# A change to a kernel

A Trainium2 kernel in raw Bass. Each change is traced through the code before it is run; then its result is given, and at the end why.

## The inputs

From the reference program:

~~~python
kernel_name = 'mk_gnn_ffn_d4_gnn_r16_c83fb4'
~~~

The reference program's inputs, by name, type and shape:

~~~text
x: float32 [3125, 256]
src: int32 [50000]
dst: int32 [50000]
edge_attr_256: float32 [50000, 256]
L0_gnn_W: float32 [256, 256]
L0_gnn_b: float32 [256]
L0_ffn_Wr: float32 [256, 8]
L0_ffn_W1s: float32 [256, 1024]
L0_ffn_b1s: float32 [1024]
L0_ffn_W2s: float32 [1024, 256]
L0_ffn_b2s: float32 [256]
L0_ffn_W1p: float32 [8, 256, 1024]
L0_ffn_b1p: float32 [8, 1024]
L0_ffn_W2p: float32 [8, 1024, 256]
L0_ffn_b2p: float32 [8, 256]
L1_gnn_W1: float32 [256, 512]
L1_gnn_b1: float32 [512]
L1_gnn_bn_gamma: float32 [512]
L1_gnn_bn_beta: float32 [512]
L1_gnn_W2: float32 [512, 256]
L1_gnn_b2: float32 [256]
L1_gnn_ln_w: float32 [256]
L1_gnn_ln_b: float32 [256]
L1_gnn_gn_w: float32 [256]
L1_gnn_gn_b: float32 [256]
L1_gnn_gn_ms: float32 [256]
L1_ffn_router_w: float32 [32, 256]
L1_ffn_router_b: float32 [32]
L1_ffn_W1: float32 [32, 256, 64]
L1_ffn_b1: float32 [32, 64]
L1_ffn_W2: float32 [32, 64, 256]
L1_ffn_b2: float32 [32, 256]
L2_gnn_W_s: float32 [256, 256]
L2_gnn_W_t: float32 [256, 256]
L2_gnn_W_attn: float32 [1, 256]
L2_gnn_W_fc: float32 [256, 256]
L2_gnn_b_fc: float32 [256]
L2_ffn_gate_w: float32 [256, 16]
L2_ffn_gate_b: float32 [16]
L2_ffn_w1: float32 [16, 256, 512]
L2_ffn_b1: float32 [16, 512]
L2_ffn_w2: float32 [16, 512, 256]
L2_ffn_b2: float32 [16, 256]
L2_ffn_gamma: float32 [256]
L2_ffn_beta: float32 [256]
L3_gnn_W: float32 [256, 256]
L3_gnn_attn_l: float32 [4, 64]
L3_gnn_attn_r: float32 [4, 64]
L3_ffn_W_fx: float32 [256, 512]
L3_ffn_b_fx: float32 [512]
L3_ffn_W_x: float32 [256, 512]
L3_ffn_b_x: float32 [512]
L3_ffn_W_slice: float32 [64, 64]
L3_ffn_b_slice: float32 [64]
L3_ffn_W_q: float32 [64, 64]
L3_ffn_W_k: float32 [64, 64]
L3_ffn_W_v: float32 [64, 64]
L3_ffn_W_out: float32 [512, 256]
L3_ffn_b_out: float32 [256]
L3_ffn_temperature: float32 [1, 8, 1, 1]
~~~

## The kernel

This version passes the check below. Parts that the changes do not touch are left out, as marked.

~~~python
from contextlib import ExitStack
import numpy as np
import concourse.bass as bass
import concourse.mybir as mybir
F32 = mybir.dt.float32
I32 = mybir.dt.int32
U32 = mybir.dt.uint32
BF16 = mybir.dt.bfloat16
F16 = mybir.dt.float16
ALU = mybir.AluOpType
ACT = mybir.ActivationFunctionType
AXX = mybir.AxisListType.X
ENG = mybir.EngineType
N = 3125
D = 256
T = 25
PT = 125
NE = 50000
EC = 391
NTE = 415
EP = 416
BIG = 1.0e30
EPS = 1e-5
class Mark:
    def __init__(self, sem, base, total, step):
        self.sem, self.base, self.total, self.step = sem, base, total, step
        self.raised = 0
    def n(self, count):
        assert 0 < count <= self.total, (count, self.total)
        return self.sem, self.base + count * self.step
# ... lines 31 to 34 left out
    def up(self):
        self.raised += 1
        assert self.raised <= self.total, self.total
        return self.sem, self.step
class Ring:
    def __init__(self, marks):
        self.marks = marks
    def up(self, k):
        return self.marks[k % len(self.marks)].up
    def n(self, k):
        return self.marks[k % len(self.marks)].n(k // len(self.marks) + 1)
class Own:
    def __init__(self, sem):
        self.sem, self.count = sem, 0
    @property
    def up(self):
        self.count += 1
        return self.sem, 1
# ... lines 53 to 55 left out
class Kit:
    def __init__(self, nc, ctx, a, out):
        self.nc, self.ctx, self.a, self.out = nc, ctx, a, out
        self.n_sems = 0
        self.spare = {"sig": [], "dma": [], "gather": []}
        self.open = []
        self.every = []
        self.bank = [ctx.enter_context(nc.psum_tensor(f"bank{i}", [128, 512], F32)) for i in range(8)]
        self.met = self.semaphore("met")
        self.own_v = Own(self.semaphore("own_v"))
        self.own_a = Own(self.semaphore("own_a"))
# ... lines 67 to 71 left out
        self.ident = self.cst[:, 0:128]
        self.tri = self.cst[:, 128:256]
        self.ones = self.cst[:, 256:384]
        self.iota = self.cst[:, 384:512]
# ... lines 76 to 79 left out
        self.idxD = sb("idxD", [128, EP], I32)
        self.eidD = sb("eidD", [128, EP], I32)
        self.locD = sb("locD", [128, EP])
# ... lines 83 to 90 left out
        self.wiD = sb("wiD", [128, EP], I32)
        self.wiS = sb("wiS", [128, EP], I32)
        self.eaB = sb("eaB", [128, D])
        self.dis = sb("dis", [128, T])
# ... lines 95 to 97 left out
        self.rs = sb("rs", [128, T])
        self.wb = sb("wb", [128, D])
        self.w_size, self.g_size = 32768, 6144
        self.big = sb("big", [128, self.w_size])
        self.small = sb("small", [128, self.g_size])
        self.w_at = self.g_at = 0
# ... lines 104 to 109 stand in the diff
        self.eaS = self.dram("eaS", [128 * (EP + T) + EC, D])
        self.ytabs = [self.dram(f"ytab{i}", [n * 128, D]) for i, n in enumerate((56, 56, 64))]
    def sb(self, name, shape, dt=F32):
        return self.ctx.enter_context(self.nc.sbuf_tensor(name, shape, dt))
    def dram(self, name, shape, dt=F32):
        return self.nc.dram_tensor(name, shape, dt, kind="Internal").ap()
    def semaphore(self, name):
        self.n_sems += 1
        return self.ctx.enter_context(self.nc.semaphore(f"{name}_{self.n_sems}"))
# ... lines 119 to 124 left out
    def g(self, cols, dt=F32):
        o = self.g_at
        self.g_at += cols
        assert self.g_at <= self.g_size, self.g_at
        x = self.small[:, o:o + cols]
        return x if dt is F32 else x.bitcast(dt)
    def mark(self, total, step=1, keep=False, kind="sig"):
        spare = self.spare[kind]
        phys = spare.pop(0) if spare and not keep else [self.semaphore(kind), 0]
        m = Mark(phys[0], phys[1], total, step)
        phys[1] += total * step
        if not keep:
            self.open.append((kind, phys))
        self.every.append(m)
        return m
    def dma(self, total=1, keep=False, kind="dma"):
        return self.mark(total, 16, keep, kind)
    def ring(self, slots, total, kind="dma", keep=False):
        return Ring([self.dma((total - r + slots - 1) // slots, keep, kind) for r in range(min(slots, total))])
# ... lines 144 to 148 left out
        at = self.loads[self.n_loads % len(self.loads)]
# ... lines 150 to 162 left out
        _, vals = self.nc.values_load_multi_w_load_instructions(
            ap, engines=(etype,), min_val=0, max_val=hi,
            skip_runtime_bounds_check_because="tile numbers are sums of comparisons, bounded by the shapes")
# ... lines 166 to 171 left out
def row_index(ix, k):
    return bass.IndirectOffsetOnAxis(ap=ix[:, k:k + 1], axis=0)
class Offsets:
    def __init__(self, K, etype, table, hi, length=EP):
        self.K, self.etype, self.table, self.hi, self.length = K, etype, table, hi, length
    def at(self, k):
        if k % 16 == 0:
            self.vals = self.K.values(self.etype, self.table[0:1, k:min(k + 16, self.length)], self.hi)
        return self.vals[k % 16]
def ln_tile(K, v, t, src, last=None):
# ... lines 182 to 184 left out
class LnStats:
    def __init__(self, K, fresh=False):
        self.K = K
        self.var, self.root = (K.mark(1) if fresh else None), K.mark(1)
    def scalar(self, a):
        K = self.K
# ... lines 191 to 194 left out
    def vector(self, v):
        K = self.K
        v.wait_ge(*self.root.n(1))
        v.reciprocal(K.rs[0:PT, :], K.sd[0:PT, :]).then_inc(*K.own_v.up)
        v.wait_ge(*K.own_v.all)
def ln_apply(K, v, t, o, src=None):
    return v.tensor_scalar(o, K.xt(t) if src is None else src, K.mv[0:PT, 2 * t:2 * t + 1], K.rs[0:PT, t:t + 1],
                           ALU.subtract, ALU.mult)
class Group:
    def __init__(self, K, n, C, TP, wt, al, slot, row):
        self.K, self.n, self.C, self.TP, self.wt, self.slot, self.row = K, n, C, TP, wt, slot, row
        self.oh = al((n * C + 1) // 2, BF16)
        self.sc = al(n * C)
        self.tot, self.pre, self.nt, self.tbe, self.off, self.cnt = (al(32) for _ in range(6))
        self.ci = al(32, I32)
        self.acc, self.tmp, self.pf, self.kf = (al(C) for _ in range(4))
        self.ki, self.pi = al(C, I32), al(C, I32)
        self.totals, self.sums, self.rows = K.mark(1), K.mark(1), K.mark(1)
    def vector(self, v, val):
        K, n, C, TP, own = self.K, self.n, self.C, self.TP, self.K.own_v
        oh, sc, tot, pre, nt, tbe, off, cnt, ci = self.oh, self.sc, self.tot, self.pre, self.nt, self.tbe, self.off, self.cnt, self.ci
        acc, tmp, pf, kf, ki, pi, wt = self.acc, self.tmp, self.pf, self.kf, self.ki, self.pi, self.wt
# ... lines 217 to 220 left out
        v.tensor_tensor(ohv, val.unsqueeze(1).broadcast_to([PT, n, C]), K.iota[0:PT, 0:n].unsqueeze(2).broadcast_to([PT, n, C]),
                        ALU.is_equal).then_inc(*own.up)
# ... lines 223 to 256 left out
        v.tensor_reduce(acc[0:PT, :], sc[0:PT, 0:n * C].rearrange("p (i c) -> p c i", c=C), AXX, ALU.add).then_inc(*own.up)
        v.wait_ge(*own.all)
        v.tensor_scalar(acc[0:PT, :], acc[0:PT, :], -1.0, None, ALU.add).then_inc(*own.up)
        v.wait_ge(*own.all)
        v.tensor_copy(self.slot, acc[0:PT, :]).then_inc(*own.up)
# ... lines 262 to 271 left out
        v.tensor_copy(self.row, tmp[0:PT, :]).then_inc(*self.rows.up)
# ... lines 273 to 288 left out
    def tensor(self, p):
        K, n, b = self.K, self.n, self.K.bank[7]
        p.wait_ge(*self.totals.n(1))
        p.matmul(b[:, 0:n], K.tri[0:PT, :], self.tot[0:PT, 0:n], start=True, stop=True)
        p.matmul(b[:, 64:64 + n], K.ones[0:PT, :], self.tot[0:PT, 0:n], start=True, stop=True).then_inc(*self.sums.up)
class Rank:
    def __init__(self, K, oh, sc, x, al):
        self.K, self.oh, self.sc, self.x = K, oh, sc, x
        self.kf, self.wf, self.lf, self.t1, self.acc = (al(EC) for _ in range(5))
        self.w16 = al((EC + 1) // 2, F16)[:, 0:EC]
        self.i1, self.slot, self.ki, self.pi = (al(EC, I32) for _ in range(4))
        self.kk, self.pf = al(EC), al(EC)
        self.tot, self.pre, self.cnt, self.nt, self.tbe, self.off, self.ends = (al(32) for _ in range(7))
        self.ci = al(32, I32)
        self.totals, self.sums = K.mark(1, keep=True), K.mark(1, keep=True)
# ... lines 304 to 306 left out
        own = self.K.own_v
# ... lines 308 to 328 left out
    def total(self, v):
        ends = self.sc[:, 0:T * EC].rearrange("p (i c) -> p i c", c=EC)[:, :, EC - 1]
        return v.tensor_copy(self.tot[:, 0:T], ends)
    def tensor(self, p):
        b = self.K.bank[7]
        p.wait_ge(*self.totals.n(1))
        p.matmul(b[:, 0:T], self.K.tri, self.tot[:, 0:T], start=True, stop=True)
        p.matmul(b[:, 64:64 + T], self.K.ones, self.tot[:, 0:T], start=True, stop=True).then_inc(*self.sums.up)
    def starts(self, v):
        own, b = self.K.own_v, self.K.bank[7]
# ... lines 339 to 357 left out
    def place(self, v, i, at):
        return v.scalar_tensor_tensor(out=self.x[:, at * EC:(at + 1) * EC], in0=self.sc[:, i * EC:(i + 1) * EC], scalar=self.off[:, i:i + 1],
                                      in1=self.ohw(i), op0=ALU.add, op1=ALU.mult)
    def slots(self, v):
        own = self.K.own_v
        v.wait_ge(*own.all)
        v.tensor_scalar(self.acc, self.acc, -1.0, None, ALU.add).then_inc(*own.up)
        v.wait_ge(*own.all)
        v.tensor_copy(self.slot, self.acc).then_inc(*own.up)
# ... lines 367 to 376 left out
        K = self.K
# ... lines 378 to 380 left out
class Sort:
    NP = 255
    NS = EC - NP
    def __init__(self, K):
        self.K = K
# ... lines 386 to 389 left out
        self.oh, self.sc = W((T * EC + 1) // 2, F16), W((T * EC + 1) // 2, F16)
        self.x = W(T * EC)
        self.at = K.w_at
        self.rank = Rank(K, self.oh, self.sc, self.x, W)
# ... lines 394 to 397 left out
        self.acc = self.x[:, 0:T * D]
# ... lines 399 to 404 left out
        self.xn, self.xT = [g(D) for _ in range(2)], [g(256) for _ in range(2)]
        self.raw, self.rawf, self.sum, self.sumI, self.locI = g(EP, I32), g(EP), W(EP), W(EP, I32), W(EP, I32)
        self.stats = LnStats(K, fresh=True)
        self.ini_d, self.preset = K.dma(), K.mark(1)
        self.keyed, self.oneh, self.deg = K.mark(1), K.mark(EC), K.mark(EC)
        self.place, self.placed = K.mark(self.NP), K.mark(self.NP)
# ... lines 411 to 416 stand in the diff
        K, a = self.K, self.K.a
        load(s, self.t_dst, self.dI, a["dst"])
        load(s, self.t_src, self.sI, a["src"])
        load(s, self.t_cst, K.cst[:, :], a["cst"])
        load(s, self.t_eps, K.epsT[:, :], a["eps"])
        load(s, self.t_lane, K.lane[:, :], a["lane"])
        load(s, self.t_tokf, K.tokf[:, :], a["tokf"])
        s.wait_ge(*self.preset.n(1))
        s.dma_start(K.recd.rearrange("(p k) f -> p (k f)", p=128), self.zero).then_inc(*self.ini_d.up)
        load(s, self.t_x, K.X[:, :].rearrange("p (t d) -> p t d", d=D), tiles(a["x"]))
        load(s, self.t_w, self.wmat, a["L0_W"])
        load(s, self.t_b, K.wb[:, :], a["L0_b"])
    def sync_tables(self, s, edges):
# ... lines 430 to 436 stand in the diff
            s.wait_ge(*self.sent.n(c))
        s.dma_start(self.raw, K.recd.rearrange("(p k) f -> p (k f)", p=128)).then_inc(*self.got.up)
        for t in range(T - 4, T):
            s.wait_ge(*self.tab.n(t))
    def vector(self, v, edges):
        K, own, r = self.K, self.K.own_v, self.rank
# ... lines 443 to 467 left out
        v.tensor_reduce(r.acc, self.x[:, 0:T * EC].rearrange("p (i c) -> p c i", c=EC), AXX, ALU.add).then_inc(*own.up)
        r.slots(v)
        v.tensor_copy(self.rowD, r.t1).then_inc(*self.rows.up)
# ... lines 471 to 473 left out
        for c in range(EC):
            if c >= 6:
                v.wait_ge(*self.deg.n(c - 5))
            v.tensor_scalar(self.ohl[c % 6][:, 0:PT], self.iota16[:, 0:PT], r.lf[:, c:c + 1], None, ALU.is_equal).then_inc(*self.oneh.up)
# ... lines 478 to 487 left out
                v.wait_ge(*self.t_lane)
            if c >= 20 and c % 14 == 6 and (c - 20) // 14 < T:
                t = (c - 20) // 14
                ln_tile(K, v, t, K.xt(t), self.stats.var if t == T - 1 else None)
        self.stats.vector(v)
# ... lines 493 to 498 stand in the diff
            if e >= 4:
                v.wait_ge(*self.placed.n(e - 3))
            v.tensor_scalar(self.ptile[e % 4], self.iota16, r.kk[:, c:c + 1], None, ALU.is_equal)
            v.tensor_scalar(self.pl[e % 4][0], self.iota16[:, 0:128], r.pf[:, c:c + 1], self.lo[:, c:c + 1], ALU.is_equal, ALU.mult)
            v.tensor_scalar(self.pl[e % 4][1], self.iota16[:, 0:128], r.pf[:, c:c + 1], self.hi[:, c:c + 1],
                            ALU.is_equal, ALU.mult).then_inc(*self.place.up)
# ... lines 505 to 515 left out
        v.tensor_scalar(K.wiD[:, :], K.wtD[:, :], 256.0, None, ALU.mult)
# ... lines 517 to 520 left out
        v.wait_ge(*self.got.n(1))
# ... lines 522 to 525 left out
        v.tensor_scalar(K.idxD[:, :], self.sumI, 7, None, ALU.logical_shift_right)
        v.tensor_scalar(self.locI, self.sumI, 127, None, ALU.bitwise_and).then_inc(*own.up)
        v.wait_ge(*own.all)
        v.tensor_scalar(K.locD[:, :], self.locI, -1.0, None, ALU.add)
    def tensor(self, p):
        K = self.K
        p.wait_ge(*self.t_cst)
        self.rank.tensor(p)
        windows = self.oh[:, 0:T * EC].rearrange("p (i c) -> p i c", c=EC)
        for c in range(EC):
            p.wait_ge(*self.oneh.n(c + 1))
            p.matmul(K.bank[6][0:PT, 0:T], self.ohl[c % 6][:, 0:PT], windows[:, :, c], start=(c == 0), stop=(c == EC - 1)).then_inc(*self.deg.up)
        p.wait_ge(*self.t_w)
        for e in range(self.NP):
# ... lines 540 to 543 left out
            if e % 10 == 7 and e // 10 < T:
# ... lines 545 to 548 left out
                p.transpose(K.bank[2 + t % 2][:, 0:PT], self.xn[t % 2][0:PT, 0:128], K.ident[0:PT, 0:PT])
                p.transpose(K.bank[2 + t % 2][:, 128:128 + PT], self.xn[t % 2][0:PT, 128:256], K.ident[0:PT, 0:PT]).then_inc(*self.flipped.up)
            if e % 10 == 2 and 1 <= e // 10 <= T:
                t = e // 10 - 1
                p.wait_ge(*self.turned.n(t + 1))
                if t >= 2:
                    p.wait_ge(*self.stored.n(t - 1))
# ... lines 556 to 579 stand in the diff
        g.wait_ge(*self.ini_d.n(1))
        for c in range(self.NS):
            if c >= 4:
                g.wait_ge(*self.sent.n(c - 4))
            if 3 <= c < 64:
                g.wait_ge(*self.deg.n(6 * (c - 2)))
            elif c >= 64:
                g.wait_ge(*self.placed.n((3 * (c - 62)) // 2))
            g.indirect_dma_start(out=K.recd, out_offset=bass.IndirectOffsetOnAxis(ap=self.rowD[:, c:c + 1], axis=0),
                                 in_=self.codeI[:, c:c + 1], in_offset=None).then_inc(*self.sent.up(c))
class SourceSort:
    def __init__(self, K, sort):
        self.K, self.sort = K, sort
        self.rank = Rank(K, sort.oh, sort.sc, sort.x[:, T * D:T * D + 2 * EC], K.W)
        self.ini = K.W(EP, I32)
        self.ini_s, self.preset, self.rows = K.dma(keep=True), K.mark(1, keep=True), K.mark(1, keep=True)
        self.of = K.W(EC)
    def sync(self, s):
        K = self.K
        s.wait_ge(*self.preset.n(1))
        s.dma_start(K.recs[0:128 * EP, :].rearrange("(p k) f -> p (k f)", p=128), self.ini).then_inc(*self.ini_s.up)
        s.wait_ge(*self.ini_s.n(1))
    def vector(self, v, step):
        K, own, r = self.K, self.K.own_v, self.rank
        if step == 8:
            v.memset(self.ini, 0).then_inc(*self.preset.up)
        if step == 12:
            r.windows(v, self.sort.sI)
        if step == 20:
            v.tensor_copy(self.of, self.sort.dI).then_inc(*own.up)
# ... lines 610 to 625 left out
        if 120 <= step < 120 + 2 * T:
# ... lines 627 to 630 left out
            elif i == 0:
                v.tensor_copy(r.acc, x).then_inc(*own.up)
            else:
                v.tensor_tensor(r.acc, r.acc, x, ALU.add).then_inc(*own.up)
        if step == 180:
# ... lines 636 to 639 left out
            v.scalar_tensor_tensor(out=K.rowS[:, :], in0=r.wf, scalar=r.kf[:, 0:1], in1=r.t1, op0=ALU.mult, op1=ALU.add).then_inc(*self.rows.up)
# ... lines 641 to 645 left out
    def tensor(self, p, step):
        if step == 92:
            self.rank.tensor(p)
class SourceScatter:
    def __init__(self, K, sort):
        self.K, self.sort = K, sort
        self.sent = K.ring(4, EC, "gather", keep=True)
        self.done = 0
    def gpsimd(self, g, count):
        K = self.K
        if self.done == 0 and count:
            g.wait_ge(*self.sort.rows.n(1))
            g.wait_ge(*self.sort.ini_s.n(1))
        for c in range(self.done, min(self.done + count, EC)):
            if c >= 4:
                g.wait_ge(*self.sent.n(c - 4))
            g.indirect_dma_start(out=K.recs, out_offset=bass.IndirectOffsetOnAxis(ap=K.rowS[:, c:c + 1], axis=0),
                                 in_=K.pkS[:, c:c + 1], in_offset=None).then_inc(*self.sent.up(c))
# ... lines 664 to 667 left out
class EdgeRows:
    NB = 5
    REST = 128 * EP
    def __init__(self, K, sort):
        self.K, self.sort = K, sort
# ... lines 673 to 679 left out
        self.got = K.ring(self.NB, EC, keep=True)
        self.put = K.ring(self.NB, EC, "gather", keep=True)
        self.g_done = self.s_done = 0
    def vector(self, v):
        K, own, r = self.K, self.K.own_v, self.sort.rank
# ... lines 685 to 702 left out
        v.scalar_tensor_tensor(out=self.rowE[:, :], in0=self.padf, scalar=self.fill, in1=r.acc, op0=ALU.mult, op1=ALU.add).then_inc(*self.indexed.up)
# ... lines 704 to 709 left out
    def blanks(self, g):
        K = self.K
        g.wait_ge(*self.indexed.n(1))
        g.wait_ge(*self.last.n(1))
        for i in range(T):
            if i >= 4:
                g.wait_ge(*self.blank.n(i - 4))
            g.indirect_dma_start(out=K.eaS, out_offset=bass.IndirectOffsetOnAxis(ap=self.gapI[:, i:i + 1], axis=0),
                                 in_=self.zero, in_offset=None).then_inc(*self.blank.up(i))
    def gpsimd(self, g, count):
        K = self.K
        for c in range(self.g_done, min(self.g_done + count, EC)):
            g.wait_ge(*self.got.n(c))
            g.indirect_dma_start(out=K.eaS, out_offset=bass.IndirectOffsetOnAxis(ap=self.rowE[:, c:c + 1], axis=0),
                                 in_=self.buf[c % self.NB], in_offset=None).then_inc(*self.put.up(c))
            self.g_done = c + 1
    def sync(self, s, count):
        K = self.K
        for c in range(self.s_done, min(self.s_done + count, EC)):
            n = min(128, NE - 128 * c)
            if c == 0:
                s.wait_ge(*self.indexed.n(1))
            if c >= self.NB:
                s.wait_ge(*self.put.n(c - self.NB))
            s.dma_start(self.buf[c % self.NB][0:n, :], K.a["ea"][128 * c:128 * c + n, :]).then_inc(*self.got.up(c))
            self.s_done = c + 1
# ... lines 736 to 740 left out
class Project:
    def __init__(self, K, n_stores, fresh=False):
        self.K = K
        self.stats = LnStats(K, fresh)
        self.xn = [K.g(D) for _ in range(2)]
        self.xT = [K.g(2 * 128) for _ in range(2)]
        self.normed, self.flipped, self.turned = K.mark(T), K.mark(T), K.mark(T)
        self.product, self.stored = K.mark(T), K.mark(n_stores)
# ... lines 749 to 752 left out
    def transpose(self, p, t):
        K = self.K
# ... lines 755 to 758 left out
        p.transpose(K.bank[t % 2][:, 128:128 + PT], self.xn[t % 2][0:PT, 128:256], K.ident[0:PT, 0:PT]).then_inc(*self.flipped.up)
    def turn(self, a, t):
        a.wait_ge(*self.flipped.n(t + 1))
        if t >= 2:
            a.wait_ge(*self.product.n(t - 1))
        a.activation(pair(self.xT[t % 2], PT), pair(self.K.bank[t % 2], PT), ACT.Copy).then_inc(*self.turned.up)
    def multiply(self, p, t, mats, width):
# ... lines 766 to 769 left out
        m.then_inc(*self.product.up)
def pair(ap, rows):
    return ap[:, 0:256].rearrange("p (c n) -> p c n", c=2)[:, :, 0:rows]
def tiles(ap):
    return ap.rearrange("(t p) d -> p t d", p=PT)
class EdgeSum:
    RG, RO, LAG = 8, 4, 3
    def __init__(self, K, acc, edge_rows=None, beside=None):
        self.K, self.acc, self.edge_rows, self.beside = K, acc, edge_rows, beside
        self.gb = [K.g(D) for _ in range(self.RG)]
        self.oh = [K.g(128) for _ in range(self.RO)]
        self.got = K.ring(self.RG, NTE, "gather")
        self.oneh, self.summed, self.added = K.mark(NTE), K.mark(NTE), K.mark(NTE)
        if edge_rows:
            self.ea = [K.g(D) for _ in range(6)]
            self.ea_in = K.ring(6, NTE)
            self.mixed, self.message = K.mark(NTE), K.mark(NTE)
    def gpsimd(self, g):
        K = self.K
        for k in range(NTE):
            if k >= self.RG:
                g.wait_ge(*self.summed.n(k - self.RG + 1))
            g.indirect_dma_start(out=self.gb[k % self.RG], out_offset=None, in_=K.tabA, in_offset=row_index(K.idxD, k)).then_inc(*self.got.up(k))
    def sync(self, s):
        if self.beside:
            self.beside.sync(s)
        if self.edge_rows:
            for k in range(NTE):
                if k >= 6:
                    s.wait_ge(*self.mixed.n(k - 5))
                s.dma_start(self.ea[k % 6], self.K.eaS[k * 128:(k + 1) * 128, :]).then_inc(*self.ea_in.up(k))
    def vector(self, v):
        K, acc = self.K, self.acc
        at = Offsets(K, ENG.DVE, K.wiD, 24 * 256)
        for i in range(1, NTE + self.LAG):
            if i <= NTE:
                k = i - 1
                if k >= self.RO:
                    v.wait_ge(*self.summed.n(k - self.RO + 1))
                v.tensor_scalar(self.oh[k % self.RO][:, 0:PT], K.iota[:, 0:PT], K.locD[:, k:k + 1], None, ALU.is_equal).then_inc(*self.oneh.up)
                if self.edge_rows:
                    gb = self.gb[k % self.RG]
                    v.wait_ge(*self.got.n(k))
                    v.wait_ge(*self.ea_in.n(k))
                    v.tensor_tensor(gb, gb, self.ea[k % 6], ALU.add).then_inc(*self.mixed.up)
            if i >= self.LAG:
                k = i - self.LAG
                rows = acc[0:PT, bass.ds(at.at(k), D)]
                v.wait_ge(*self.summed.n(k + 1))
                if k:
                    v.wait_ge(*self.added.n(k))
                v.tensor_tensor(rows, rows, K.bank[k % 4][0:PT, 0:D], ALU.add).then_inc(*self.added.up)
            if self.beside:
                self.beside.vector(v, i)
        v.wait_ge(*self.added.all)
    def scalar(self, a):
        if self.edge_rows:
            for k in range(NTE):
                gb = self.gb[k % self.RG]
                a.wait_ge(*self.mixed.n(k + 1))
                a.activation(gb, gb, ACT.Relu).then_inc(*self.message.up)
    def tensor(self, p):
        for k in range(NTE):
            p.wait_ge(*self.oneh.n(k + 1))
            if self.edge_rows:
                p.wait_ge(*self.message.n(k + 1))
            else:
                p.wait_ge(*self.got.n(k))
            if k >= 4:
                p.wait_ge(*self.added.n(k - 3))
# ... lines 840 to 845 stand in the diff
    def vector(self, v):
        K, own = self.K, self.K.own_v
        v.wait_ge(*self.t_b)
        for t in range(T):
            at = self.acc[0:PT, t * D:(t + 1) * D]
            v.scalar_tensor_tensor(out=at, in0=at, scalar=K.dis[0:PT, t:t + 1], in1=K.wb[0:PT, :], op0=ALU.mult, op1=ALU.add).then_inc(*own.up)
# ... lines 852 to 855 left out
class Moe:
    def __init__(self, K, layer, E, top, F, NT, key, router, rbias, ecols, shared=False, post=None, side=None):
        self.K, self.layer, self.E, self.top, self.F, self.NT, self.ecols, self.shared = K, layer, E, top, F, NT, ecols, shared
# ... lines 859 to 861 left out
        C = self.C
        K.w_at, K.g_at = 0, 0
# ... lines 864 to 889 left out
        if shared:
# ... lines 891 to 893 left out
            self.out2, self.added = K.mark(T), K.mark(T)
        self.normed, self.flipped, self.turned = K.mark(T), K.mark(T), K.mark(T)
        self.logits = K.mark(T)
        self.x_out = K.ring(4, T)
        K.close()
        K.g_at = kept[1]
# ... lines 900 to 907 left out
        K.g_at = kept[1]
# ... lines 909 to 916 left out
        self.rows_in = K.ring(self.RX, NT, "gather")
        self.w_in = K.ring(self.RW, NT)
# ... lines 919 to 921 left out
        self.y_out = K.ring(self.RY2, NT)
        K.close()
        K.w_at, K.g_at = (0 if top == 2 else kept[0]), kept[1]
# ... lines 925 to 942 left out
        K, a, E = self.K, self.K.a, self.E
# ... lines 944 to 964 left out
    def scores_vector(self, v):
        K, E = self.K, self.E
# ... lines 967 to 969 left out
        for i in range(T + 3):
# ... lines 971 to 975 left out
            if i >= 3 and self.shared:
# ... lines 977 to 979 left out
                v.tensor_tensor(self.ysh[0:PT, :], K.bank[5][0:PT, 0:D], K.wb[0:PT, :], ALU.add).then_inc(*self.added.up)
                v.wait_ge(*self.added.n(t + 1))
# ... lines 982 to 986 left out
        K, E, own = self.K, self.E, self.K.own_v
# ... lines 988 to 1002 left out
    def scores_flip(self, p, t):
        K = self.K
# ... lines 1005 to 1008 left out
        p.transpose(K.bank[t % 2][:, 128:128 + PT], self.xn[t % 4][0:PT, 128:256], K.ident[0:PT, 0:PT]).then_inc(*self.flipped.up)
    def scores_tensor(self, p):
        K, E, F = self.K, self.E, self.F
# ... lines 1012 to 1015 left out
        for t in range(T + 1):
# ... lines 1017 to 1035 left out
            if t >= 1 and self.shared:
# ... lines 1037 to 1039 left out
                if u:
                    p.wait_ge(*self.added.n(u))
# ... lines 1042 to 1045 left out
    def scores_scalar(self, a):
        K = self.K
# ... lines 1048 to 1050 left out
        for i in range(T + 1):
            if i >= 1 and self.shared:
                self.scores_gelu(a, i - 1, 0)
            if i < T:
# ... lines 1055 to 1057 left out
                a.activation(pair(self.xT[i % 2], PT), pair(K.bank[i % 2], PT), ACT.Copy).then_inc(*self.turned.up)
                a.wait_ge(*self.normed.n(i + 1))
                a.dma_start(K.tabA[i * PT:(i + 1) * PT, :], self.xn[i % 4][0:PT, :]).then_inc(*self.x_out.up(i))
# ... lines 1061 to 1072 left out
    def group_vector(self, v):
        K, own, top, E = self.K, self.K.own_v, self.top, self.E
# ... lines 1075 to 1080 left out
        v.tensor_copy(self.iota16, K.iota).then_inc(*own.up)
# ... lines 1082 to 1091 left out
        for c in range(self.C):
# ... lines 1093 to 1097 left out
            v.tensor_scalar(ohk[0:PT, 64:128], self.iota16[0:PT, 0:64], kf[0:PT, c:c + 1], K.tokf[:, 0:1],
                            ALU.is_equal, ALU.mult).then_inc(*self.placed.up)
# ... lines 1100 to 1124 left out
    def expert_gpsimd(self, g):
        K = self.K
        for k in range(self.NT):
            if k >= self.RX:
                g.wait_ge(*self.e_flip.n(k - self.RX + 1))
            g.indirect_dma_start(out=self.xg[k % self.RX], out_offset=None, in_=K.tabA, in_offset=row_index(self.tix, k)).then_inc(*self.rows_in.up(k))
# ... lines 1131 to 1136 left out
    def expert_vector(self, v):
        K, NT, nh, hc, nch = self.K, self.NT, self.nh, self.hc, self.nch
        at = Offsets(K, ENG.DVE, self.wi2, (self.E - 1) * nch, 64)
        v.wait_ge(*self.t_b1)
        for i in range(NT + self.LS):
            if i < NT:
# ... lines 1143 to 1145 left out
                v.tensor_copy(self.bsel[i % self.RB][0:hc, 0:nch], self.b1[0:hc, bass.ds(off, nch)]).then_inc(*self.e_bias.up)
# ... lines 1147 to 1155 left out
        K, NT, nh, nch, hc, F = self.K, self.NT, self.nh, self.nch, self.hc, self.F
        at = Offsets(K, ENG.PE, self.wiB, (self.E - 1) * self.w2, 64)
# ... lines 1158 to 1195 left out
        K, NT, nh, hc = self.K, self.NT, self.nh, self.hc
        at = Offsets(K, ENG.Activation, self.wi1, (self.E - 1) * self.ecols, 64)
# ... lines 1198 to 1225 left out
    def combine_gpsimd(self, g):
        K = self.K
        for c in range(self.C):
            if c >= self.RY:
                g.wait_ge(*self.c_row.n(c - self.RY + 1))
            g.indirect_dma_start(out=self.yr[c % self.RY], out_offset=None, in_=K.ytabs[self.layer],
                                 in_offset=row_index(self.si, c)).then_inc(*self.y_in.up(c))
    def combine_vector(self, v):
        K, own, E, top = self.K, self.K.own_v, self.E, self.top
# ... lines 1235 to 1270 left out
        K, own = self.K, self.K.own_v
# ... lines 1272 to 1280 left out
        K, own = self.K, self.K.own_v
# ... lines 1282 to 1303 left out
        K = self.K
# ... lines 1305 to 1310 left out
    def combine_tensor(self, p):
        K, E = self.K, self.E
# ... lines 1313 to 1325 left out
    def combine_scalar(self, a):
        K, E = self.K, self.E
# ... lines 1328 to 1337 left out
        K = self.K
# ... lines 1339 to 1367 left out
    def vector(self, v):
        self.scores_vector(v)
        self.K.meet(v, "v")
        self.group_vector(v)
        self.K.meet(v, "v")
        self.expert_vector(v)
        self.K.meet(v, "v")
        self.combine_vector(v)
        self.K.meet(v, "v")
# ... lines 1377 to 1385 left out
    def tensor(self, p):
        self.scores_tensor(p)
        self.K.meet(p, "p")
        self.group_tensor(p)
        self.K.meet(p, "p")
        self.expert_tensor(p)
        self.K.meet(p, "p")
        self.combine_tensor(p)
        self.K.meet(p, "p")
# ... lines 1395 to 1409 left out
class SideWork:
    def __init__(self, edges, edge_count, source, source_count):
        self.edges, self.edge_count, self.source, self.source_count = edges, edge_count, source, source_count
    def gpsimd(self, g, i):
        if self.edges:
            self.edges.gpsimd(g, self.edge_count[i])
        self.source.gpsimd(g, self.source_count[i])
    def sync(self, s, i):
        if self.edges:
            self.edges.sync(s, self.edge_count[i])
class L1Table:
    def __init__(self, K):
        K.w_at = K.g_at = 0
        self.acc, self.h1, self.h2 = K.W(T * D), K.W(4 * N), K.W(2 * N)
class L1Mlp:
    CHUNKS = [(i * 500, min(500, N - i * 500)) for i in range(7)]
    def __init__(self, K, tab, source):
        self.K, self.tab, self.source = K, tab, source
        g = K.g
        K.g_at = 0
# ... lines 1430 to 1442 left out
        self.part, self.total = K.mark(2), K.mark(2)
        self.var2, self.root2, self.scale2, self.final = K.mark(2), K.mark(2), K.mark(1), K.mark(1)
        self.back, self.out = K.mark(T), K.mark(T)
    def sync(self, s):
        a = self.K.a
        load(s, self.t_w1, self.w1, a["L1_w1"])
        load(s, self.t_w2, self.w2, a["L1_w2"])
        load(s, self.t_vec, self.vec, a["L1_vec"])
# ... lines 1451 to 1461 left out
    def tensor(self, p):
        K, acc = self.K, self.tab.acc
# ... lines 1464 to 1499 left out
        K = self.K
# ... lines 1501 to 1526 left out
        K, own = self.K, self.K.own_v
# ... lines 1528 to 1612 left out
class L2Project(Project):
    def __init__(self, K, source):
        self.source = source
        W, g = K.W, K.g
        K.w_at = K.g_at = 0
        self.ps, self.pt, self.acc = W(T * DP, BF16), W(T * DP, BF16), W(T * D)
# ... lines 1619 to 1631 left out
        self.part = [K.mark(2 * T) for _ in range(3)]
        self.got, self.tab = K.dma(), K.ring(4, T)
    def parts(self, t, i):
        return self.prj[2 * (t % 5) + i][0:PT, :], (self.ps, self.pt)[i][0:PT, t * 2 * DP:t * 2 * DP + 3 * DL]
    def gpsimd(self, g):
        for t in range(T):
            if t:
                g.wait_ge(*self.product.n(t))
            self.source.gpsimd(g, 3)
        self.source.gpsimd(g, EC)
    def sync(self, s):
        K, a = self.K, self.K.a
# ... lines 1644 to 1655 left out
        K, own = self.K, self.K.own_v
# ... lines 1657 to 1724 left out
def split_sum(K, p, z, ohT, tab, at, row, identB):
    rows = row.bitcast(BF16)
# ... lines 1727 to 1731 left out
class L2Max:
    def __init__(self, K, proj):
        self.K, self.pr = K, proj
        g = K.g
        K.w_at, K.g_at = proj.w_end, 0
        self.gb = [g(DP) for _ in range(8)]
        self.oh = [g(128) for _ in range(8)]
# ... lines 1739 to 1743 left out
        self.got = K.ring(8, NTE, "gather")
# ... lines 1745 to 1747 left out
    def sync(self, s):
        K, ps = self.K, self.pr.ps
        for t in range(T):
            if t >= 4:
                s.wait_ge(*self.sources.n(t - 4))
            s.dma_start(K.tabB[t * PT:(t + 1) * PT, 0:DP], ps[0:PT, t * 2 * DP:(t + 1) * 2 * DP].bitcast(F32)).then_inc(*self.sources.up(t))
        for t in range(T - 4, T):
            s.wait_ge(*self.sources.n(t))
    def gpsimd(self, g):
        K = self.K
        for k in range(NTE):
            if k >= 8:
                g.wait_ge(*self.z.n(k - 7))
            g.indirect_dma_start(out=self.gb[k % 8], out_offset=None, in_=K.tabT, in_offset=row_index(K.idxS, k)).then_inc(*self.got.up(k))
    def vector(self, v):
        K, pr = self.K, self.pr
# ... lines 1764 to 1793 left out
        K, pr = self.K, self.pr
# ... lines 1795 to 1815 left out
        K, pr = self.K, self.pr
        at = Offsets(K, ENG.PE, pr.wi2[0], 24 * 2 * DP)
# ... lines 1818 to 1841 left out
class L2Combine:
    def __init__(self, K, proj):
        self.K, self.pr = K, proj
        g = K.g
        K.w_at, K.g_at = proj.w_end, 0
# ... lines 1847 to 1850 left out
        self.scale, self.shift = g(32), g(32)
# ... lines 1852 to 1855 left out
    def gpsimd(self, g):
        g.memset(self.pr.acc[0:PT, :], 0.0).then_inc(*self.cleared.up)
        g.wait_ge(*self.cleared.n(1))
    def vector(self, v):
        K, pr, own = self.K, self.pr, self.K.own_v
# ... lines 1861 to 1896 left out
        K, pr = self.K, self.pr
# ... lines 1898 to 1911 left out
    def sync(self, s):
        for t in range(T):
            s.wait_ge(*self.filled.n(t + 1))
            s.dma_start(self.K.tabB[t * PT:(t + 1) * PT, DP:DP + D + 1], self.row[t % 4][0:PT, :]).then_inc(*self.out.up(t))
        for t in range(T - 4, T):
            s.wait_ge(*self.out.n(t))
class L2Sum:
    RB = 12
    def __init__(self, K, proj):
        self.K, self.pr = K, proj
        g = K.g
        K.w_at, K.g_at = proj.w_end, 0
        free = proj.ps.bitcast(F32)
        self.gb = [free[:, i * (DP + D + 1):(i + 1) * (DP + D + 1)] for i in range(self.RB)]
        self.oh = [g(128) for _ in range(7)]
        self.ohT = [g(64, BF16) for _ in range(3)]
        self.oh2 = [g(128) for _ in range(2)]
        self.sc = [g(4) for _ in range(4)]
        self.jk = g(D)
        self.got = K.ring(self.RB, NTE, "gather")
        (self.oneh, self.flipped, self.turned, self.z, self.scored, self.score, self.gap, self.expo, self.weighted,
         self.summed, self.added) = (K.mark(NTE) for _ in range(11))
    def gpsimd(self, g):
        K = self.K
        for k in range(NTE):
            if k >= self.RB:
                g.wait_ge(*self.summed.n(k - self.RB + 1))
            g.indirect_dma_start(out=self.gb[k % self.RB], out_offset=None, in_=K.tabB, in_offset=row_index(K.idxD, k)).then_inc(*self.got.up(k))
    def vector(self, v):
        K, pr = self.K, self.pr
        at = Offsets(K, ENG.DVE, K.wiD, 24 * D)
        for i in range(NTE + 7):
# ... lines 1944 to 1961 left out
            if i >= 7:
                k = i - 7
                rows = pr.acc[0:PT, bass.ds(at.at(k), D)]
# ... lines 1965 to 1975 left out
        K = self.K
# ... lines 1977 to 1993 left out
        K, pr = self.K, self.pr
        at = Offsets(K, ENG.PE, pr.wi2[1], 24 * 2 * DP)
# ... lines 1996 to 2016 left out
class L2Out:
    def __init__(self, K, proj):
        self.K, self.pr = K, proj
        K.w_at, K.g_at = proj.w_end, 0
        self.mf = K.g(2 * D)
        self.xT = [K.g(256) for _ in range(2)]
        self.t_f, self.t_b = K.ticket(), K.ticket()
        self.flipped, self.turned, self.product, self.out = (K.mark(T) for _ in range(4))
    def sync(self, s):
        a = self.K.a
        load(s, self.t_f, self.mf, a["L2_Wf"])
        load(s, self.t_b, self.K.wb[:, :], a["L2_bf"])
    def vector(self, v):
        K, own = self.K, self.K.own_v
# ... lines 2031 to 2039 left out
    def tensor(self, p):
        K, acc = self.K, self.pr.acc
# ... lines 2042 to 2059 left out
AW = D + 4
WA = D + 8
class L3Project(Project):
    def __init__(self, K):
        W, g = K.W, K.g
        K.w_at = K.g_at = 0
        self.acc, self.ft = W(T * AW), W(T * WA)
# ... lines 2067 to 2083 left out
        K, a = self.K, self.K.a
# ... lines 2085 to 2093 left out
        K, own = self.K, self.K.own_v
# ... lines 2095 to 2097 left out
        for w, scale in ((self.wi8, 24.0), (self.wiA, float(AW)), (self.wi4, 4.0)):
# ... lines 2099 to 2111 left out
        K = self.K
# ... lines 2113 to 2122 left out
        K = self.K
# ... lines 2124 to 2140 left out
class L3Max:
    RG = 8
    def __init__(self, K, proj):
        self.K, self.pr = K, proj
        g = K.g
        K.w_at, K.g_at = proj.w_end, 0
        self.oh, self.no = [g(128) for _ in range(4)], [g(64, BF16) for _ in range(4)]
        self.dg, self.tm = [g(512) for _ in range(4)], [g(4) for _ in range(4)]
        self.gb = [g(AW) for _ in range(self.RG)]
        self.got, self.kept_rows = K.ring(self.RG, NTE, "gather"), K.ring(self.RG, NTE)
        self.oneh, self.spread, self.field, self.top, self.kept = (K.mark(NTE) for _ in range(5))
    def gpsimd(self, g):
        K = self.K
        for k in range(NTE):
            if k >= self.RG:
                g.wait_ge(*self.kept_rows.n(k - self.RG))
                g.wait_ge(*self.spread.n(k - self.RG + 1))
            g.indirect_dma_start(out=self.gb[k % self.RG], out_offset=None, in_=K.tabC, in_offset=row_index(K.idxD, k)).then_inc(*self.got.up(k))
    def sync(self, s):
        K = self.K
        for k in range(NTE):
            s.wait_ge(*self.got.n(k))
            s.dma_start(K.eaS[k * 128:(k + 1) * 128, :], self.gb[k % self.RG][:, 0:D]).then_inc(*self.kept_rows.up(k))
        for k in range(NTE - self.RG, NTE):
            s.wait_ge(*self.kept_rows.n(k))
# ... lines 2166 to 2188 left out
    def scalar(self, a):
        K, pr = self.K, self.pr
        for k in range(NTE):
# ... lines 2192 to 2194 left out
            gb = self.gb[k % self.RG]
# ... lines 2196 to 2208 left out
class L3Shift:
    def __init__(self, K, proj):
        self.K, self.pr = K, proj
        K.w_at, K.g_at = proj.w_end, 0
        self.t1 = K.g(T * 4)
# ... lines 2214 to 2229 left out
class L3Sum:
    GB, RO, RG = 8, 18, 8
    def __init__(self, K, proj):
# ... lines 2233 to 2244 left out
    def sync(self, s):
        K = self.K
        for k in range(NTE):
            if k >= self.RG:
                s.wait_ge(*self.summed.n(k - self.RG + 1))
            s.dma_start(self.gb[k % self.RG][:, 0:D], K.eaS[k * 128:(k + 1) * 128, :]).then_inc(*self.got.up(k))
    def gpsimd(self, g):
        for k in range(NTE):
            rows = self.gb[k % self.RG][:, 0:D].rearrange("p (h c) -> p h c", h=4)
            g.wait_ge(*self.got.n(k))
            g.wait_ge(*self.expo.n(k // self.GB + 1))
            g.tensor_tensor(rows, rows, self.pr.EX[:, 4 * k:4 * k + 4].unsqueeze(2).broadcast_to([128, 4, 64]), ALU.mult).then_inc(*self.weighted.up)
    def vector(self, v):
        K, pr, own, GB = self.K, self.pr, self.K.own_v, self.GB
        at = Offsets(K, ENG.DVE, pr.wiA, 24 * AW)
        for i in range(NTE + 15):
# ... lines 2261 to 2289 left out
            if i >= 15:
                k = i - 15
                rows = pr.acc[0:PT, bass.ds(at.at(k), AW)]
# ... lines 2293 to 2316 left out
    def tensor(self, p):
        K, pr, GB = self.K, self.pr, self.GB
        at = Offsets(K, ENG.PE, pr.wi8, 24 * 24)
        for i in range(NTE + 13):
# ... lines 2321 to 2334 left out
            if i >= 13:
# ... lines 2336 to 2338 left out
                if k >= 4:
                    p.wait_ge(*self.added.n(k - 3))
                p.matmul(K.bank[4 + k % 4][0:PT, 0:AW], self.oh[k % self.RO][:, 0:PT], self.gb[k % self.RG], start=True, stop=True).then_inc(*self.summed.up)
class L3Elu:
    def __init__(self, K, proj):
        self.K, self.pr = K, proj
        K.w_at, K.g_at = proj.w_end, 0
        self.dn = K.g(T * 4)
        self.e1 = [K.g(D) for _ in range(3)]
        self.low, self.expo = K.mark(T), K.mark(T)
# ... lines 2349 to 2378 left out
class Slices:
    def __init__(self, K):
# ... lines 2381 to 2426 left out
    def gpsimd(self, g):
        self.K.meet(g, "g")
        self.K.meet(g, "g")
    def tensor(self, p):
# ... lines 2431 to 2443 left out
        for i in range(T + 4):
# ... lines 2445 to 2465 left out
            if i < T:
# ... lines 2467 to 2470 left out
                p.transpose(K.bank[0][:, 128:128 + PT], self.xn[i % 2][0:PT, 128:256], K.ident[0:PT, 0:PT]).then_inc(*self.flipped.up)
# ... lines 2472 to 2517 left out
    def scalar(self, a):
        K = self.K
        self.stats.scalar(a)
        for i in range(T + 2):
# ... lines 2522 to 2525 left out
            if i < T:
# ... lines 2527 to 2529 left out
                a.activation(pair(self.xT[i % 2], PT), pair(K.bank[0], PT), ACT.Copy).then_inc(*self.turned.up)
        K.meet(a, "a")
        a.wait_ge(*self.ready.n(1))
        a.activation(self.at[0:64, :], self.at[0:64, :], ACT.Exp).then_inc(*self.expa.up)
        K.meet(a, "a")
        for t in range(T):
# ... lines 2536 to 2538 left out
            a.activation(self.wT[t % 3].rearrange("p (j n) -> p j n", j=4)[:, :, 0:PT],
                         K.bank[t % 3][:, :].rearrange("p (j n) -> p j n", j=4)[:, :, 0:PT], ACT.Copy).then_inc(*self.w_turn.up)
    def vector(self, v):
# ... lines 2542 to 2624 left out
        v.tensor_tensor(atv, atv, m8.unsqueeze(2).broadcast_to([64, 8, 64]), ALU.subtract).then_inc(*self.ready.up)
# ... lines 2626 to 2645 left out
def build(nc, a, out):
    ctx = ExitStack()
    with ctx:
        K = Kit(nc, ctx, a, out)
        sort = Sort(K)
        edges = EdgeRows(K, sort)
        K.close()
# ... lines 2653 to 2659 stand in the diff
                 side=SideWork(edges, (6, 3, 36), source, (0, 2, 0)))
        l1 = L1Table(K)
        l1_sum = EdgeSum(K, l1.acc, edge_rows=edges)
        K.close()
        l1_mlp = L1Mlp(K, l1, source)
        K.close()
# ... lines 2666 to 2691 left out
        def _(v):
            sort.vector(v, edges)
            K.meet(v, "v")
            l0_sum.vector(v)
# ... lines 2696 to 2726 left out
        def _(a):
            sort.scalar(a)
# ... lines 2729 to 2859 left out
def layouts(i):
# ... lines 2861 to 2864 left out
    def rows(m):
# ... lines 2866 to 2927 left out
~~~

## The check

Each version is built for the chip and then run in the instruction-level simulator with its race detector on. The run must end, and the outputs must be finite and agree with the reference within bounds. A version can fail by a data race, a semaphore race, a deadlock, NaN or inf, wrong values, a read of memory that it has not written, or a refusal by the build. The simulator fills memory that was never written with NaN and refuses most reads of bytes that still belong to an earlier tile.

## Change 1, to the kernel above

~~~diff
--- before.py
+++ after.py
@@ -104,6 +104,7 @@
         self.recd = self.dram("recd", [128 * EP, 1], I32)
         self.recs = self.dram("recs", [128 * EP + EC, 1], I32)
         self.tabA = self.dram("tabA", [N, D])
+        self.tabP = self.dram("tabP", [N, 3 * D // 2])
         self.tabB = self.dram("tabB", [N, 386 + D + 1])
         self.tabT = self.dram("tabT", [N, 386])
         self.tabC = self.dram("tabC", [N, AW])
@@ -411,6 +412,11 @@
         self.rows = K.mark(1)
         self.root_d, self.ready = K.mark(1), K.mark(1)
         self.normed, self.flipped, self.turned, self.product, self.stored = (K.mark(T) for _ in range(5))
+        self.high, self.middle, self.less1, self.less2 = (K.mark(T) for _ in range(4))
+        wide = 3 * D // 2
+        room = [x[:, i * wide:(i + 1) * wide] for x in (self.oh.bitcast(F32), self.sc.bitcast(F32)) for i in range(12)]
+        self.parts = [x.bitcast(BF16) for x in room + [self.x[:, T * D:T * D + wide]]]
+        self.negI = g(64, BF16)
         self.tab, self.got = K.ring(4, T), K.dma()
         self.sent = K.ring(4, self.NS, "gather")
     def sync(self, s):
@@ -430,7 +436,7 @@
         K = self.K
         for t in range(T):
             s.wait_ge(*self.stored.n(t + 1))
-            s.dma_start(K.tabA[t * PT:(t + 1) * PT, :], self.acc[0:PT, t * D:(t + 1) * D]).then_inc(*self.tab.up(t))
+            s.dma_start(K.tabP[t * PT:(t + 1) * PT, :], self.parts[t][0:PT, :].bitcast(F32)).then_inc(*self.tab.up(t))
             if t < 20:
                 edges.sync(s, 2)
         for c in range(self.NS - 4, self.NS):
@@ -493,6 +499,8 @@
         v.memset(K.wtD[:, :], 0.0).then_inc(*own.up)
         v.wait_ge(*self.root_d.n(1))
         v.reciprocal(K.dis[0:PT, :], self.degs[0:PT, 0:T]).then_inc(*self.ready.up)
+        v.wait_ge(*self.ready.n(1))
+        v.tensor_tensor(K.rs[0:PT, :], K.rs[0:PT, :], K.dis[0:PT, :], ALU.mult).then_inc(*own.up)
         v.wait_ge(*own.all)
         for e in range(self.NP):
             c = self.NS + e
@@ -556,24 +564,39 @@
                 for c in range(2):
                     m = p.matmul(K.bank[4 + t % 2][0:PT, 0:D], pair(self.xT[t % 2], PT)[:, c, :], self.wmat[:, c * D:(c + 1) * D], start=(c == 0), stop=(c == 1))
                 m.then_inc(*self.product.up)
+            if e % 10 == 3 and 1 <= e // 10 <= T:
+                t = e // 10 - 1
+                p.wait_ge(*self.high.n(t + 1))
+                p.matmul(K.bank[4 + t % 2][0:PT, 0:D], self.negI[0:PT, 0:PT], self.parts[t][0:PT, 0:D], start=False, stop=True, skip_group_check=True).then_inc(*self.less1.up)
+            if e % 10 == 4 and 1 <= e // 10 <= T:
+                t = e // 10 - 1
+                p.wait_ge(*self.middle.n(t + 1))
+                p.matmul(K.bank[4 + t % 2][0:PT, 0:D], self.negI[0:PT, 0:PT], self.parts[t][0:PT, D:2 * D], start=False, stop=True, skip_group_check=True).then_inc(*self.less2.up)
     def scalar(self, a):
         K = self.K
         a.wait_ge(*self.t_eps)
         self.stats.scalar(a)
         a.wait_ge(*self.t_cst)
         a.wait_ge(*self.deg.all)
+        a.activation(self.negI, K.ident, ACT.Copy, scale=-1.0).then_inc(*K.own_a.up)
         a.activation(self.degs[0:PT, 0:T], K.bank[6][0:PT, 0:T], ACT.Sqrt, bias=K.ones[0:PT, 0:1]).then_inc(*self.root_d.up)
-        a.wait_ge(*self.ready.n(1))
+        a.wait_ge(*K.own_a.all)
         for i in range(T + 1):
+            if i >= 1:
+                t = i - 1
+                h, part = K.bank[4 + t % 2][0:PT, 0:D], self.parts[t][0:PT, :]
+                a.wait_ge(*self.product.n(t + 1))
+                a.activation(self.acc[0:PT, t * D:(t + 1) * D], h, ACT.Copy)
+                a.activation(part[:, 0:D], h, ACT.Copy).then_inc(*self.high.up)
+                a.wait_ge(*self.less1.n(t + 1))
+                a.activation(part[:, D:2 * D], h, ACT.Copy).then_inc(*self.middle.up)
+                a.wait_ge(*self.less2.n(t + 1))
+                a.activation(part[:, 2 * D:3 * D], h, ACT.Copy).then_inc(*self.stored.up)
             if i < T:
                 a.wait_ge(*self.flipped.n(i + 1))
                 if i >= 2:
                     a.wait_ge(*self.product.n(i - 1))
                 a.activation(pair(self.xT[i % 2], PT), pair(K.bank[2 + i % 2], PT), ACT.Copy).then_inc(*self.turned.up)
-            if i >= 1:
-                t = i - 1
-                a.wait_ge(*self.product.n(t + 1))
-                a.activation(self.acc[0:PT, t * D:(t + 1) * D], K.bank[4 + t % 2][0:PT, 0:D], ACT.Copy, scale=K.dis[0:PT, t:t + 1]).then_inc(*self.stored.up)
     def gpsimd(self, g):
         K = self.K
         g.wait_ge(*self.rows.n(1))
@@ -840,6 +863,51 @@
             p.matmul(self.K.bank[k % 4][0:PT, 0:D], self.oh[k % self.RO][:, 0:PT], self.gb[k % self.RG], start=True, stop=True).then_inc(*self.summed.up)
             if self.beside:
                 self.beside.tensor(p, k)
+class PartSum:
+    RG, RO, LAG = 8, 4, 3
+    def __init__(self, K, acc, beside):
+        self.K, self.acc, self.beside = K, acc, beside
+        self.gb = [K.g(3 * D // 2) for _ in range(self.RG)]
+        self.oh = [K.g(64, BF16) for _ in range(self.RO)]
+        self.got = K.ring(self.RG, NTE, "gather")
+        self.oneh, self.summed, self.added = K.mark(NTE), K.mark(NTE), K.mark(NTE)
+    def gpsimd(self, g):
+        K = self.K
+        for k in range(NTE):
+            if k >= self.RG:
+                g.wait_ge(*self.summed.n(k - self.RG + 1))
+            g.indirect_dma_start(out=self.gb[k % self.RG], out_offset=None, in_=K.tabP, in_offset=row_index(K.idxD, k)).then_inc(*self.got.up(k))
+    def sync(self, s):
+        self.beside.sync(s)
+    def vector(self, v):
+        K, acc = self.K, self.acc
+        at = Offsets(K, ENG.DVE, K.wiD, 24 * 256)
+        for i in range(1, NTE + self.LAG):
+            if i <= NTE:
+                k = i - 1
+                if k >= self.RO:
+                    v.wait_ge(*self.summed.n(k - self.RO + 1))
+                v.tensor_scalar(self.oh[k % self.RO], K.iota, K.locD[:, k:k + 1], None, ALU.is_equal).then_inc(*self.oneh.up)
+            if i >= self.LAG:
+                k = i - self.LAG
+                rows = acc[0:PT, bass.ds(at.at(k), D)]
+                v.wait_ge(*self.summed.n(k + 1))
+                if k:
+                    v.wait_ge(*self.added.n(k))
+                v.tensor_tensor(rows, rows, K.bank[k % 4][0:PT, 0:D], ALU.add).then_inc(*self.added.up)
+            self.beside.vector(v, i)
+        v.wait_ge(*self.added.all)
+    def tensor(self, p):
+        for k in range(NTE):
+            parts = self.gb[k % self.RG].bitcast(BF16)
+            p.wait_ge(*self.oneh.n(k + 1))
+            p.wait_ge(*self.got.n(k))
+            if k >= 4:
+                p.wait_ge(*self.added.n(k - 3))
+            for c in range(3):
+                m = p.matmul(self.K.bank[k % 4][:, 0:D], self.oh[k % self.RO], parts[:, c * D:(c + 1) * D], start=(c == 0), stop=(c == 2))
+            m.then_inc(*self.summed.up)
+            self.beside.tensor(p, k)
 class L0Out:
     def __init__(self, K, acc, t_b):
         self.K, self.acc, self.t_b = K, acc, t_b
@@ -2653,7 +2721,7 @@
         K.w_at, K.g_at = sort.at, 0
         sort_s = SourceSort(K, sort)
         source = SourceScatter(K, sort_s)
-        l0_sum = EdgeSum(K, sort.acc, beside=sort_s)
+        l0_sum = PartSum(K, sort.acc, sort_s)
         l0_out = L0Out(K, sort.acc, sort.t_b)
         K.close()
         m0 = Moe(K, 0, 8, 2, 1024, 56, "L0_", "L0_wr", "L0_br", 4096, shared=True, post=post_add,
~~~

### Trace

1. Hunks in order.
- Kit: new DRAM table `tabP` [3125, 384] F32.
- `Sort.__init__`: four marks of T; `self.parts`, 25 BF16 views over `oh`, `sc` and the tail of `x`; `negI`, 64 words of small memory.
- `sync_tables`: stores `parts[t]` to `tabP` where `acc` went to `tabA`.
- `Sort.vector`: `K.rs` multiplied by `K.dis`.
- `Sort.tensor`: two BF16 accumulating matmuls per tile into bank 4+t%2 (`less1`, `less2`).
- `Sort.scalar`: builds `negI`, drops its `ready` wait, moves evacuation ahead of the xT copy, and writes acc plus three parts.
- `PartSum`: 8 slots of 384 words, 4 BF16 one-hots, three matmuls per edge tile in banks 0..3.
- build: `l0_sum = PartSum(...)`.

2. Sizes of `parts`. `oh` and `sc` are each (25*391+1)//2 = 4888 words. Twelve pieces of 384 end at 4608. The 25th is x[6400:6784], inside 9775. That gives 12+12+1 = 25 = T views, each 768 BF16 elements. The store bitcasts [125, 768] back to [125, 384] F32, which is the `tabP` row. Rows 24*125..3124 end the table, so all 3125 rows are written. Closed.

3. Is the memory under `parts` free? `oh` is read by PE as `windows` through c=390. ACT passes `a.wait_ge(*self.deg.all)` first. `x` is last read by `tensor_reduce(r.acc, self.x...)`, before the `oneh` loop. `sc` is read by `place` and `total`, ahead of that reduce as far as printed. ACT's first write to `acc` or `parts` also waits `product.n(1)`, which needs a transpose of `xn`, normed by DVE. The lines allocating `ptile`, `pl`, `codeI` and the edge buffers (394 to 397, 399 to 404, 673 to 679) are left out; no printed line puts them there. `SourceSort` takes `oh`, `sc` and x[6400:7182] again, but after the meet, and `sync_tables` ends by waiting `tab.n(t)` for the last four t. With four ring slots that covers all 25 stores. Closed on the printed lines.

4. Removed `ready` wait on ACT. ACT no longer reads `K.dis`. Does some write lose its order? The `degs` write precedes `root_d`, which DVE waits for. The acc writes are ordered by product, as step 3 has it. Nothing hangs on the dropped wait.

5. DVE scaling. `reciprocal(K.dis...)` increments `ready`; `v.wait_ge(*self.ready.n(1))` follows; then rs = rs*dis with `own.up`, then `v.wait_ge(*own.all)` before the e loop. `rs` itself was waited for in `stats.vector`. This wait matters: the Trainium skill's VectorE page says the DRAIN does not make a same-engine read-after-write safe. The algebra: ((x-mean)*rs*dis) @ W equals dis*(LN(x) @ W), because dis is per row and bias is added only in `L0Out`. The old version scaled on evacuation by the same dis. The normalisation of tiles lies in left-out lines, but `normed` can only be used after the statistics. Later stages recompute `rs` through `LnStats.vector`. Values agree.

6. PE and ACT handshake, by hand.
- e=7: flip 0. ACT i=0: turned=1.
- e=12: product 0 in bank 4. e=13: PE waits high>=1. ACT i=1 waits product>=1, copies acc and the high part, high=1.
- PE less1=1; ACT middle=1; e=14: PE less2=1; ACT stored=1. ACT then waits flipped>=2, which comes at e=17, so turned=2; e=22 uses it.
- Middle, t=12: product at e=132, which waits stored>=11, tile 10 done; 133, 134 follow; bank 4 again.
- Last, t=24: flip at e=247, product e=252, less1 e=253, less2 e=254. NP is 255, so e=254 exists; ACT i=25 finishes stored=25.
Each new mark reaches exactly 25. Does the swapped order in ACT make a cycle? Iteration i evacuates i-1, whose product came at 10(i-1)+12, before flip i at 10i+7. PE reaches that flip only past e=10i+4, which ACT serves before turning i. DVE and gpsimd depend on `placed`, and PE's new waits depend on ACT alone. No cycle.

7. Does accumulation with start=False find its bits? Product c=0 has start=True on bank 4+t%2 and c=1 accumulates. The Trainium skill's PSUM page says a matmul without `first_mm` adds where the bit is set. Columns 0:256 on partitions 0..124 are set by the product. Another start in that bank would clear them; printed writers use banks 2/3 (flip), 6 (deg) and 7 (rank). The placement matmuls' bank is in left-out lines; bank 4/5 already hold the product through the following e steps, since ACT may read late, so a sharing would have collided before. ACT reading between groups is synchronised by high, middle and stored.

8. Bank collision. ACT's acc copy carries no increment, but the next copy does. ACT is a strict FIFO engine, so `high` covers the earlier read. PE's less1 waits for it; ACT's middle copy waits less1; less2 waits middle; the last copy waits less2. The product two tiles later waits stored. Closed.

9. `negI`. ident is ready by `t_cst`; the write increments own_a, ACT waits `K.own_a.all`, and PE reads `negI` only after `high`. Operands are [125,125] and [125,256], both BF16 in SBUF, output F32 in PSUM: legal. Its result is minus part. The residual h - hi is held in F32, then h - hi - mid; three BF16 parts keep about 24 bits. The split is as good as F32.

10. `PartSum`. Small memory: 8*384 + 4*64 = 3328 of 6144 words. One-hot is [128,128] BF16 from F32 iota, exact 0/1; locD is -1 on padding, so such rows are zero. Trips: k=0 gathers slot 0, bank 0; k=4 waits added>=1; k=8 gather waits summed>=1; k=414 uses slot 6, bank 2. The c=0 start clears, c=1,2 accumulate, and the increment sits on the third. MATMULs complete in order, so slot and one-hot reuse are covered by summed. DVE at i=417 adds k=414, final. The output on partitions 125..127 is zero and unread. `beside` uses bank 7. A gather index on padding is row 0, written. Does the 3328-word area reach something live past 2560? Only the left-out allocation of `EdgeRows` could tell; `Moe` resets g_at to 0 while those edges still run, so they cannot rest on low small memory.

11. Missing methods: `PartSum` has no `scalar`. `EdgeSum.scalar` did nothing without edge_rows; the engine bodies of build are partly left out, and no printed line calls `l0_sum.scalar`. `tabA` is next written by `Moe.scores_scalar` before its gathers, so its lost sort-time writer has no printed reader. Four more semaphores in the sort stage are few, and closed marks are reused.

12. Weighing: no fault is found in ordering, sizes, bits or values. The riskiest new access is the start=False matmul onto bank 4+t%2 between ACT reads, closed by `p.wait_ge(*self.high.n(t + 1))` and `p.wait_ge(*self.middle.n(t + 1))`. The residual risk is unseen aliasing of `oh`/`sc`. The version is expected to pass.

Verdict before the run: it passes the check (chance of passing: 84 in 100).

### Result

The version passed the check. It also gave the right result on a Trainium2 chip.

## Why change 1 passed

A near version failed with a data race:

~~~text
PsumBankConflict: PSUM bank conflict (core 0): PE WRITE(bank4) and the earlier Activation READ(bank4) both use PSUM bank 4, partitions 0-31, and nothing orders them: the earlier instruction is Activation instruction #6 and engine PE is only synchronized with Activation instructions through #5.
Prior Instruction I-47962 : ACT Activation out=[dt.float32@big_set+10558:[[32768, 125], [1, 256]]] in=[dt.float32@bank4_set:[[512, 125], [1, 256]], 0, 1, 0] func=ActivationFunctionType.Copy 
[cut]
~~~

From that version to this one (the hunks that bear on the fault; 3 others are left out):

~~~diff
--- before.py
+++ after.py
@@ -583,10 +585,8 @@
             if i >= 1:
                 t = i - 1
-                h, part = K.bank[4 + t % 2][0:PT, 0:D], self.parts[t % 4][0:PT, :]
-                if t >= 4:
-                    a.wait_ge(*self.tab.n(t - 4))
+                h, part = K.bank[4 + t % 2][0:PT, 0:D], self.parts[t][0:PT, :]
                 a.wait_ge(*self.product.n(t + 1))
+                a.activation(self.acc[0:PT, t * D:(t + 1) * D], h, ACT.Copy)
                 a.activation(part[:, 0:D], h, ACT.Copy).then_inc(*self.high.up)
-                a.activation(self.acc[0:PT, t * D:(t + 1) * D], h, ACT.Copy)
                 a.wait_ge(*self.less1.n(t + 1))
                 a.activation(part[:, D:2 * D], h, ACT.Copy).then_inc(*self.middle.up)
~~~

After each product, bank 4+t%2 is read by ACT four times (the acc copy and three part copies), and between those reads PE writes into it twice more with `start=False`. The weak place is the unscaled copy `a.activation(self.acc[0:PT, t * D:(t + 1) * D], h, ACT.Copy)`, which carries no increment. It is safe because it stands before `a.activation(part[:, 0:D], h, ACT.Copy).then_inc(*self.high.up)`. PE waits on `high` before the first subtraction, and the Trainium skill's PSUM page calls the ScalarE queue strict FIFO, so the later copy's completion covers the earlier one.

In the near version the two copies stood the other way round. PE's `p.wait_ge(*self.high.n(t + 1))` was already there, but it covered only the part copy. The message fits: the ACT read is a Copy of bank4 [125, 256] into F32 in `big`, which is the acc copy. It is Activation instruction #6, and PE is synchronized only through #5, the copy that raised `high`.

The later pairs close in turn: `less1`, then `middle`, then `less2`, then `stored` before the bank's next product. Giving each tile its own view in `parts` also makes the dropped `tab` wait unnecessary. The collision rule is on the PSUM page (bank by 32-partition quadrant) and in the message.

The trace in hindsight. The forecast was right. Step 8 decided it: "ACT's acc copy carries no increment, but the next copy does" is exactly the order that the near version lacked. Recounted: 12 pieces of 384 words end at 4608 of 4888, 25 views serve 25 tiles, the last matmul of tile 24 falls at e=254 of 255, and 8*384 + 4*64 = 3328. Step 12 credits the `high` wait, which the near version had as well; step 8 holds the full reason. Steps 3, 7, 10 and 11 rested partly on left-out lines: the aliases of `oh` and `sc`, the bank of the placement matmuls, the `EdgeRows` space, and the absence of a `scalar` call. The pass settles these doubts for the checker, and the correct chip result is consistent with it.

To carry over. When a PSUM bank is read by several ACT copies and PE then accumulates into it again, ordered after them by nothing but the increment of one ACT compute instruction or drain, check that this increment sits on the last of those copies, or on an ACT compute instruction or drain issued after it; one unsignalled copy issued after that increment then leaves the bank in conflict.
